# A change to a kernel

A Trainium2 kernel in raw Bass. Each change is traced through the code before it is run; then its result is given, and at the end why.

## The inputs

From the reference program:

~~~python
kernel_name = 'mk_seq_postln_d1_jaxref_r8_88bb48'
~~~

The reference program's inputs, by name, type and shape:

~~~text
L0_attn_X: float32 [8, 256, 256]
L0_attn_ln_g: float32 [256]
L0_attn_ln_b: float32 [256]
L0_attn_Wq: float32 [256, 256]
L0_attn_bq: float32 [256]
L0_attn_Wk: float32 [256, 256]
L0_attn_bk: float32 [256]
L0_attn_Wv: float32 [256, 256]
L0_attn_bv: float32 [256]
L0_attn_Wo: float32 [256, 256]
L0_attn_bo: float32 [256]
L0_ffn_gate_w: float32 [64, 256]
L0_ffn_gate_up_proj: float32 [64, 256, 192]
L0_ffn_down_proj: float32 [64, 96, 256]
L0_ffn_shared_gate_w: float32 [192, 256]
L0_ffn_shared_up_w: float32 [192, 256]
L0_ffn_shared_down_w: float32 [256, 192]
~~~

## The kernel

This version passes the check below. Parts that the changes do not touch are left out, as marked.

~~~python
from contextlib import ExitStack
import numpy as np
import concourse.bass as bass
from concourse import mybir
ALU = mybir.AluOpType
ACT = mybir.ActivationFunctionType
AX = mybir.AxisListType.X
F32 = mybir.dt.float32
BF16 = mybir.dt.bfloat16
U32 = mybir.dt.uint32
P = 128
D = 256
KD = D // P
NB = 8
S = 256
TILES = S // P
NT = NB * TILES
T = NB * S
NH = 16
DH = D // NH
HH = P // DH
E = 64
TOPK = 6
CAP = 64
FI = 96
SI = 2 * FI
NSLOT = E * CAP
NPAIR = E // 2
CLEARS = NSLOT // P // 8
EPS = 1e-5
Q_SCALE = DH ** -0.5
COPIES = ((0, 3), (3, 2), (5, 1))
STACK = 6 * DH
NEGMAX = 3
MASKED = -1e30
SENT = 2
C_PROB = D
C_SENT = C_PROB + E
C_TOKEN = C_SENT + SENT
ROW = C_TOKEN + 1
AWAY = 65536.0
CHOOSE_STEPS = 11
ROUTE_STEPS = 18
WRING = 8
GRING = 4
XRING = 8
XLEAD = 6
EXTRA = 8
SUMS = 4
RRING = 6
def moe_block_kernel(nc, io):
    with ExitStack() as ctx:
        def sb(name, shape, dt=F32):
            return ctx.enter_context(nc.sbuf_tensor(name, shape, dt))
        def sem(name):
            return ctx.enter_context(nc.semaphore(name))
        def sems(name, n):
            return [sem(f"{name}{i}") for i in range(n)]
        def dram(name, shape, dt=F32):
            return nc.dram_tensor(name, shape, dt, kind="Internal").ap()
        parts_d = dram("parts_d", (2, 4, 3, P, S), BF16)
        slots_d = dram("slots_d", (NSLOT, ROW))
        sums_d = dram("sums_d", (SUMS * T, D))
        ident = sb("ident", [P, P])
        ident_bf = sb("ident_bf", [P, P], BF16)
        before = sb("before", [P, P], BF16)
        ones_bf = sb("ones_bf", [P, P], BF16)
        upper = sb("upper", [P, P], BF16)
        lower = sb("lower", [P, P], BF16)
        slot_base = sb("slot_base", [P, TILES, E])
        neg_half = sb("neg_half", [P, TILES])
        sum_base = sb("sum_base", [P, 2])
        wq = sb("wq", [P, KD, D])
        wk = sb("wk", [P, KD, D])
        wv = sb("wv", [P, KD, D])
        wo = sb("wo", [P, NH // 4, D])
        wgate = sb("wgate", [P, KD, E + 2 * SI])
        wsd = sb("wsd", [FI, 2, D])
        cols = sb("cols", [P, 8])
        bias_row = sb("bias_row", [1, 2, D])
        bias_part = sb("bias_part", [1, 3, 2, D], BF16)
        bias_rest = sb("bias_rest", [1, 2, D])
        bias3 = sb("bias3", [3, 2, D], BF16)
        x_all = sb("x_all", [P, NT, D])
        stats1 = sb("stats1", [P, TILES, 6])
        mv1 = sb("mv1", [P, TILES, 2])
        ve1 = sb("ve1", [P, TILES])
        rstd1 = sb("rstd1", [P, TILES])
        xn = sb("xn", [P, TILES, D])
        xnT = sb("xnT", [P, KD, S])
        parts = sb("parts", [P, 4, 3, S], BF16)
        rest = sb("rest", [P, 4, S])
        qs = sb("qs", [P, 2, NH, S], BF16)
        ks = sb("ks", [P, 2, NH, S], BF16)
        vs = sb("vs", [P, 2, TILES, NH, 2 * DH])
        negmax = sb("negmax", [P, TILES, NH])
        negmax_rest = sb("negmax_rest", [P, TILES, NH])
        negmax_part = sb("negmax_part", [P, TILES, 3, NH], BF16)
        negmaxT = sb("negmaxT", [3 * NH, S], BF16)
        probs = sb("probs", [P, 2, 3 * 512])
        rowsum = sb("rowsum", [P, S])
        rinv = sb("rinv", [P, S])
        oT = sb("oT", [P, NH // 4, S])
        z = sb("z", [P, TILES, D])
        stats2 = sb("stats2", [P, TILES, 6])
        mv2 = sb("mv2", [P, TILES, 2])
        ve2 = sb("ve2", [P, TILES])
        rstd2 = sb("rstd2", [P, TILES])
        row = sb("row", [P, 2, TILES, ROW])
        x1T = sb("x1T", [P, KD, S])
        logits = sb("logits", [P, TILES, E])
        lmax = sb("lmax", [P, TILES])
        lexp = sb("lexp", [P, TILES, E])
        lsum = sb("lsum", [P, TILES])
        linv = sb("linv", [P, TILES])
        top8 = sb("top8", [P, TILES, 8])
        left = sb("left", [P, TILES, E + SENT])
        chosen = sb("chosen", [P, TILES, E], BF16)
        earlier = sb("earlier", [P, TILES, E], BF16)
        kept = sb("kept", [P, TILES, E])
        slot = sb("slot", [P, TILES, E])
        slots_of = sb("slots_of", [P, TILES, 8])
        away = sb("away", [P, TILES, 8])
        slot_idx = sb("slot_idx", [P, 2, TILES, 8], U32)
        hraw = sb("hraw", [P, NT, 2 * SI])
        wgu = sb("wgu", [P, WRING, 2, KD, 2 * FI])
        wdn = sb("wdn", [FI, WRING, 2, D])
        zeros = sb("zeros", [P, 4 * ROW])
        hT = sb("hT", [FI, 2, TILES, 2, P])
        gate = sb("gate", [P, 2, FI])
        hid = sb("hid", [P, 2, FI])
        hidT = sb("hidT", [FI, 2, P])
        no_token = sb("no_token", [P, 1])
        table = sb("table", [P, 1])
        dest_idx = sb("dest_idx", [P, GRING], U32)
        stats3 = sb("stats3", [P, 2, 6])
        mv3 = sb("mv3", [P, 2, 2])
        ve3 = sb("ve3", [P, 2])
        rstd3 = sb("rstd3", [P, 4])
        shift3 = sb("shift3", [P, 2])
        attend_flat = probs[:].rearrange("p a b -> p (a b)")
        gx = attend_flat[:, 0:XRING * ROW].rearrange("p (c r) -> p c r", c=XRING)
        eo = oT[:]
        gxT = z[:].rearrange("p i (k q) -> p i k q", k=KD)
        half_sum = xn[:]
        result = rest[:]
        weights_flat = wgu[:].rearrange("p n e k i -> p (n e k i)")
        sums = weights_flat[:, 0:RRING * SUMS * D].rearrange("p (c j d) -> p c j d", c=RRING, j=SUMS)
        places = []
        for n, flat in ((10, qs[:].rearrange("p a h t -> p (a h t)").bitcast(F32)),
                        (4, parts[:].rearrange("p m c t -> p (m c t)").bitcast(F32)),
                        (2, vs[:].rearrange("p a b h d -> p (a b h d)"))):
            width = KD * 2 * FI
            places += [flat[:, i * width:(i + 1) * width].rearrange("p (k i) -> p k i", k=KD) for i in range(n)]
        wdn_extra = ks[:].rearrange("p a h t -> p (a h t)").bitcast(F32).rearrange("p (n e d) -> p n e d", e=2, d=D)
        LATER_EXTRA = {**{c: c % WRING for c in range(2 * WRING, NPAIR - GRING) if c % WRING < GRING},
                       **{c: c % WRING - 1 for c in range(NPAIR - GRING + 1, NPAIR)}}
        def user_before(c):
            first = c in LATER_EXTRA and c - WRING not in LATER_EXTRA
            return LATER_EXTRA[c] if first else c - WRING
        LOADS = dict(zip((1, 3, 5, 7, 9, 11, 12, 14, 15, 17, 18, 20, 21, 23, 24, 25),
                         (*range(2 * WRING, 2 * WRING + GRING), *range(NPAIR - GRING + 1, NPAIR),
                          *range(2 * WRING + GRING, NPAIR - GRING + 1))))
        def gate_up_of(c, e):
            if c < EXTRA or c in LATER_EXTRA:
                return places[2 * LATER_EXTRA.get(c, c) + e]
            return wgu[:, c % WRING, e]
        def down_of(c):
            return wdn_extra[0:FI, LATER_EXTRA.get(c, c)] if c < EXTRA or c in LATER_EXTRA else wdn[:, c % WRING]
        psM = [ctx.enter_context(nc.psum_tensor(f"psM{i}", [P, 512], F32)) for i in range(2)]
        psE = [ctx.enter_context(nc.psum_tensor(f"psE{i}", [P, 512], F32)) for i in range(2)]
        psO = [ctx.enter_context(nc.psum_tensor(f"psO{i}", [P, 512], F32)) for i in range(2)]
        psG = [ctx.enter_context(nc.psum_tensor(f"psG{i}", [P, 512], F32)) for i in range(2)]
        y_bank = [psE[0], psE[1], psG[0], psG[1]]
        qk_bank = [psG[1], psO[0]]
        peak_bank = [psM[0], psM[1], psE[0], psE[1]]
        wq_in = sem("wq_in")
        wkv_in = sem("wkv_in")
        weights_in = sem("weights_in")
        small_in = sem("small_in")
        bias3_in = sem("bias3_in")
        filled = sem("filled")
        x_in = sems("x_in", 3)
        consts = sem("consts")
        pool_step = sem("pool_step")
        setup_v = sem("setup_v")
        route_init = sem("route_init")
        bias_split = sem("bias_split")
        stats1_done = sem("stats1_done")
        mv1_done = sem("mv1_done")
        ve1_done = sem("ve1_done")
        rstd1_done = sem("rstd1_done")
        xn_done = sem("xn_done")
        xT_ps = sem("xT_ps")
        xnT_done = sem("xnT_done")
        qk_ps = sem("qk_ps")
        part1_done = sem("part1_done")
        rest_done = sem("rest_done")
        part2_done = sem("part2_done")
        part3_done = sem("part3_done")
        v_ps = sem("v_ps")
        vs_done = sem("vs_done")
        parts_out = sems("parts_out", 2)
        stack_in = sems("stack_in", 2)
        peak_ps = sem("peak_ps")
        peak_read = sem("peak_read")
        negmax_step = sem("negmax_step")
        negmaxT_ps = sem("negmaxT_ps")
        negmaxT_done = sem("negmaxT_done")
        negmax_in = sems("negmax_in", 2)
        score_ps = sem("score_ps")
        exp_done = sem("exp_done")
        pv_ps = sem("pv_ps")
        rowsum_done = sem("rowsum_done")
        rinv_done = sem("rinv_done")
        oT_done = sem("oT_done")
        wo_ps = sem("wo_ps")
        z_done = sem("z_done")
        stats2_done = sem("stats2_done")
        mv2_done = sem("mv2_done")
        ve2_done = sem("ve2_done")
        rstd2_done = sem("rstd2_done")
        x1_done = sem("x1_done")
        x1T_ps = sem("x1T_ps")
        x1T_done = sem("x1T_done")
        gate_ps = sem("gate_ps")
        logits_done = sem("logits_done")
        hraw_done = sem("hraw_done")
        route_step = sem("route_step")
        lexp_done = sem("lexp_done")
        rank_ps = sem("rank_ps")
        rank_read = sem("rank_read")
        x1_kept = sem("x1_kept")
# ... lines 234 to 240 left out
        dest_cols = sem("dest_cols")
        slots_in = sems("slots_in", XRING)
        wexp_first = sems("wexp_first", EXTRA)
        wexp_last = sems("wexp_last", GRING - 1)
        wexp_in = sems("wexp_in", WRING)
        gT_ps = sem("gT_ps")
# ... lines 247 to 254 left out
        eo_high = sem("eo_high")
        dest_step = sem("dest_step")
        dest_done = sem("dest_done")
        eo_out = sems("eo_out", GRING)
        sums_in = sems("sums_in", RRING)
        half_done = sem("half_done")
# ... lines 261 to 268 left out
        def count(b, per, k):
            it, c = b
            v = per * c + k
            return v if it is None else it * (2 * per) + v
        def count_half(b, per, k):
            it, c = b
            v = per * (c // 2) + k
            return v if it is None else it * per + v
        def wait(eng, s, value):
            if isinstance(value, int) and value <= 0:
                return
            eng.wait_ge(s, value)
        def wait_alone(eng, s, value):
            if isinstance(value, int) and value <= 0:
                return
            eng.wait_ge(s, value)
            if not isinstance(value, int):
                eng.nop(nofuse=True)
        def later(b, n):
            return (b[0], b[1] + n)
        def par(b):
            return b[1] % 2
        def tile_of(b, t):
            return count(b, TILES, t)
        def run(eng, step):
            def at(it, i):
                step(*[(it, b) if 0 <= b < NB else None for b in (i + 1, i, i - 1, i - 2)])
            for i in range(-1, 2):
                at(None, i)
            with eng.Fori(0, 2) as it:
                for i in range(2, 4):
                    at(it, i)
            for i in range(NB - 2, NB + 2):
                at(None, i)
        H_GROUPS = ((0, 2), (2, NB - 1), (NB - 1, NB))
        def group_of(b):
            return [lo <= b[1] < hi for lo, hi in H_GROUPS].index(True)
        def last_seq(b):
            return b is not None and b[0] is None and b[1] == NB - 1
        def pair_steps(eng, step):
            for c in range(WRING + GRING):
                step((None, c))
            with eng.Fori(0, NPAIR // WRING - 2) as it:
                for c in range(WRING + GRING, 2 * WRING + GRING):
                    step((it, c))
            for c in range(NPAIR - GRING, NPAIR):
                step((None, c))
        def nth(p, per, k):
            it, c = p
            v = per * c + k
            return v if it is None else it * (WRING * per) + v
        def nth_slot(p, ring, per, k):
            it, c = p
            v = per * (c // ring) + k
            return v if it is None else it * (WRING // ring * per) + v
        block = ctx.enter_context(nc.Block())
        @block.sync
        def _(sp):
# ... lines 327 to 343 left out
            def write_parts(b):
                wait_alone(sp, stack_in[par(b)], count_half(b, 16 * 12, 0))
                wait_alone(sp, part3_done, count(b, 2, 2))
                sp.dma_start(parts_d[par(b)].rearrange("m c p t -> p (m c) t"),
                             parts[:].rearrange("p m c t -> p (m c) t")).then_inc(parts_out[par(b)], 16)
            gu_rows = io["gate_up"].rearrange("(n e) (k p) i -> n p e k i", e=2, p=P)
            dn_rows = io["down"].rearrange("(n e) i d -> n i e d", e=2)
            def load_weights(c, signal):
                for e in range(2):
                    sp.dma_start(gate_up_of(c, e), gu_rows[c, :, e]).then_inc(signal, 16)
                sp.dma_start(down_of(c), dn_rows[c]).then_inc(signal, 16)
            def stack(b):
                wait_alone(sp, parts_out[par(b)], count_half(b, 16, 16))
                wait_alone(sp, score_ps, count(b, 12, -12))
                src = parts_d[par(b)].rearrange("m c (d h) t -> m (c d) (h t)", h=HH)
                for m in range(2):
                    heads = slice(HH * m, HH * m + HH)
                    for part, (c0, n) in enumerate(COPIES):
                        sp.dma_start(qs[DH * c0:DH * (c0 + n), par(b), heads, :],
                                     src[m, 0:DH * n]).then_inc(stack_in[par(b)], 16)
                        sp.dma_start(ks[DH * c0:DH * (c0 + n), par(b), heads, :],
                                     src[2 + m, DH * part:DH * (part + 1)].unsqueeze(0).broadcast_to(
                                         (n, DH, HH * S))).then_inc(stack_in[par(b)], 16)
            def negmax_rows(b):
                wait_alone(sp, negmaxT_done, count(b, 1, 1))
                for c in range(3):
                    sp.dma_start(qs[STACK + c:STACK + c + 1, par(b)],
                                 negmaxT[NH * c:NH * (c + 1), :]).then_inc(negmax_in[par(b)], 16)
            def step(f, m, a, r):
                if m:
                    negmax_rows(m)
                if f:
                    write_parts(f)
                    stack(f)
                if f and f[0] is None and f[1] == NB - 1:
                    for c in range(EXTRA, EXTRA + WRING):
                        load_weights(c, wexp_in[c % WRING])
# ... lines 381 to 390 left out
            def load_pair(c):
                for used in (eo_low, eo_high, dest_done):
                    wait(sp, used, c - XRING + 1)
                sp.dma_start(gx[:, c % XRING], slot_rows[:, c]).then_inc(slots_in[c % XRING], 16)
            for c in range(XLEAD):
                load_pair(c)
            for p in range(NPAIR):
                if p + XLEAD < NPAIR:
                    load_pair(p + XLEAD)
                if p in LOADS:
                    c = LOADS[p]
                    sp.wait_ge(dn_ps, user_before(c) + 1)
                    load_weights(c, wexp_last[c - (NPAIR - GRING + 1)] if c > NPAIR - GRING else wexp_in[c % WRING])
            for c in range(GRING):
                sp.wait_ge(eo_out[c], 16 * NPAIR // GRING)
            sum_rows = sums_d.rearrange("(j n p) d -> n p j d", j=SUMS, p=P)
            for n in range(NT):
# ... lines 408 to 414 left out
        def _(pool):
            g = nc.gpsimd
            def power_in(b):
                wait_alone(pool, mv1_done, count(b, TILES, TILES))
                g.tensor_scalar(ve1[:], mv1[:, :, 1], EPS, None, ALU.add).then_inc(ve1_done, 1)
                wait(pool, ve1_done, count(b, 1, 1))
                g.tensor_tensor(rstd1[:], ve1[:], neg_half[:], ALU.pow).then_inc(rstd1_done, 1)
# ... lines 422 to 439 left out
            for i in range(2):
                g.iota(row[:, i, :, C_TOKEN], [[P, TILES]], base=1 + (i - 2) * S, channel_multiplier=1,
                       allow_small_or_imprecise_dtypes=True).then_inc(consts, 1)
            power_in((None, 0))
# ... lines 444 to 447 left out
            def background(b):
                wait_alone(pool, stack_in[par(b)], count_half(b, 16 * 12, 16 * 12))
                pool.dma_start(sums_flat[:, bass.ds(count(b, piece, 0), piece)].rearrange("p (n w) -> p n w", w=blank),
                               zeros[:, 0:blank].unsqueeze(1).broadcast_to((P, piece // blank, blank))
                               ).then_inc(filled, 16)
            def clear_slots(i):
                for n in range(CLEARS * i, CLEARS * (i + 1)):
                    pool.dma_start(slots_flat[:, n * 4 * ROW:(n + 1) * 4 * ROW], zeros[:]).then_inc(sent[n % 2], 16)
            def power_mid(b):
                wait_alone(pool, mv2_done, count(b, TILES, TILES))
                g.tensor_scalar(ve2[:], mv2[:, :, 1], EPS, None, ALU.add).then_inc(ve2_done, 1)
                wait(pool, ve2_done, count(b, 1, 1))
                g.tensor_tensor(rstd2[:], ve2[:], neg_half[:], ALU.pow).then_inc(rstd2_done, 1)
            def dispatch(b, t):
                if t == 0:
                    wait_alone(pool, sent[par(b)], count_half(b, 16 * 6 * TILES, 16 * CLEARS))
                    token = row[:, par(b), :, C_TOKEN]
                    g.tensor_scalar(token, token, float(2 * S), None, ALU.add).then_inc(dest_cols, 1)
                    wait_alone(pool, dest_cols, count(b, 1, 1))
                    wait_alone(pool, x1_done, count(b, TILES, TILES))
# ... lines 468 to 474 left out
            def step(f, m, a, r):
                if f and (f[0] is not None or f[1] > 0):
                    power_in(f)
                if m:
# ... lines 479 to 481 left out
                if r:
                    dispatch(r, 0)
                    dispatch(r, 1)
                if f and f[0] is None and f[1] < 2:
                    clear_slots(f[1])
                if f and f[0] is None and f[1] == 2:
                    for i in range(2):
                        pool.wait_ge(sent[i], 16 * CLEARS)
            run(pool, step)
            pool.wait_ge(filled, 16 * NB)
            def scatter(p):
                c = p[1] % GRING
                wait_alone(pool, eo_low, nth(p, 1, 1))
                wait_alone(pool, eo_high, nth(p, 1, 1))
                wait_alone(pool, dest_done, nth(p, 1, 1))
                if p[1] >= 2:
                    q = later(p, -2)
                    wait_alone(pool, eo_out[q[1] % GRING], nth_slot(q, GRING, 16, 16))
                g.indirect_dma_start(out=sums_d, out_offset=bass.IndirectOffsetOnAxis(
                    ap=dest_idx[:, c:c + 1], axis=0), in_=eo[:, c], in_offset=None,
                    bounds_check=SUMS * T - 1, oob_is_err=False, compute_op=ALU.add).then_inc(eo_out[c], 16)
            pair_steps(pool, scatter)
            for n in range(NT):
                i = n % 2
                pool.wait_ge(mv3_done, n + 1)
                g.tensor_scalar(ve3[:, i:i + 1], mv3[:, i, 1:2], EPS, None, ALU.add).then_inc(ve3_done, 1)
                pool.wait_ge(ve3_done, n + 1)
                g.tensor_tensor(rstd3[:, n % 4:n % 4 + 1], ve3[:, i:i + 1], neg_half[:, 0:1], ALU.pow).then_inc(
                    rstd3_done, 1)
        @block.scalar
        def _(act):
            s = nc.scalar
            act.wait_ge(small_in, 32)
            def transpose_out(b):
                wait(act, xT_ps, count(b, 1, 1))
                wait(act, v_ps, count(b, 1, 0))
                for k in range(KD):
                    s.activation(xnT[:, k], psM[0][:, k * S:(k + 1) * S], ACT.Identity,
                                 bias=cols[:, 2 + k:3 + k], scale=cols[:, k:k + 1]).then_inc(xnT_done, 1)
            def part1(b, i):
                if i == 0:
                    if b[0] is None and b[1] == 0:
                        act.wait_ge(setup_v, 3)
                    before_b = later(b, -1)
                    if before_b[0] is not None or before_b[1] >= 0:
                        wait(act, parts_out[par(before_b)], count_half(before_b, 16, 16))
                wait(act, qk_ps, count(b, 2, i + 1))
                for m in range(2):
                    s.activation(parts[:, 2 * i + m, 0], qk_bank[i][:, m * S:(m + 1) * S], ACT.Identity,
                                 bias=cols[:, 4 + 2 * i + m:5 + 2 * i + m]).then_inc(part1_done, 1)
            def part2(b, i):
                wait(act, rest_done, count(b, 4, 2 * i + 2))
                s.copy(parts[:, 2 * i:2 * i + 2, 1], rest[:, 2 * i:2 * i + 2]).then_inc(part2_done, 1)
            def values(b):
                wait(act, v_ps, count(b, 1, 1))
                wait(act, pv_ps, count(b, 4, -4))
                s.copy(vs[:, par(b), :, :, 0:DH],
                       psG[1][:].rearrange("p (t h d) -> p t h d", t=TILES, h=NH)).then_inc(vs_done, 1)
            def exponents(b, lo, hi):
                for u in range(lo, hi):
                    grp, j = divmod(u, 3)
                    wait(act, score_ps, count(b, 12, u + 1))
                    if j == 0:
                        wait(act, pv_ps, count(b, 4, max(grp - 1, 0)))
                    s.activation(probs[:, grp % 2, 512 * j:512 * (j + 1)], psE[u % 2][:],
                                 ACT.Exp).then_inc(exp_done, 1)
            def negmax_out(b):
                wait(act, negmaxT_ps, count(b, 1, 1))
                prev = later(b, -1)
                if prev[0] is not None or prev[1] >= 0:
                    wait(act, negmax_in[par(prev)], count_half(prev, 48, 48))
                s.copy(negmaxT[:], psO[1][0:3 * NH, 0:S // 2].bitcast(BF16)).then_inc(negmaxT_done, 1)
            def x1T_out(b):
                wait(act, x1T_ps, count(b, 1, 1))
                wait(act, gate_ps, count(b, 2, 0))
                s.copy(x1T[:].rearrange("p k t -> p (k t)"), psG[0][:]).then_inc(x1T_done, 1)
            def gate_out(b):
                for t in range(TILES):
                    wait(act, gate_ps, count(b, 2, t + 1))
                    wait(act, route_step, count(b, ROUTE_STEPS, 0))
                    s.copy(logits[:, t], psG[1 - t][:, 0:E]).then_inc(logits_done, 1)
                    s.copy(hraw[:, bass.ds(tile_of(b, t), 1)].rearrange("p o n -> p (o n)"),
                           psG[1 - t][:, E:E + 2 * SI]).then_inc(hraw_done, 1)
            def keep_x1(b):
                wait(act, x1_done, count(b, TILES, TILES))
                s.copy(x_all[:, bass.ds(tile_of(b, 0), TILES)], row[:, par(b), :, 0:D]).then_inc(x1_kept, 1)
            def router_exp(b):
                wait(act, route_step, count(b, ROUTE_STEPS, 2))
                s.activation(lexp[:], lexp[:], ACT.Exp).then_inc(lexp_done, 1)
            def shared_silu(n):
                lo, hi = H_GROUPS[n]
                act.wait_ge(hraw_done, TILES * hi)
                gates_of = hraw[:, TILES * lo:TILES * hi, 0:SI]
                s.activation(gates_of, gates_of, ACT.Silu).then_inc(h_silu, 1)
            def shared_T(b):
                wait(act, hT_ps, count(b, 1, 1))
                wait(act, sd_ps, count(b, 1, -1))
                s.copy(hT[:, par(b)].rearrange("p t c q -> p (t c q)"), psM[par(b)][0:FI, :]).then_inc(hT_done, 1)
# ... lines 580 to 619 left out
            def rows_T(p):
                i = p[1] % 2
                wait(act, gT_ps, nth(p, 1, 1))
                wait(act, gu_ps, nth(p, 1, -1))
                s.copy(gxT[:, i].rearrange("p k q -> p (k q)"), psG[i][:, 0:D]).then_inc(gT_done, 1)
            def gates(p):
                i = p[1] % 2
                wait(act, gu_ps, nth(p, 1, 1))
                wait(act, hid_done, nth(p, 1, -1))
                s.activation(gate[:, i], psO[i][:, 0:FI], ACT.Silu).then_inc(silu_done, 1)
            def outputs_high(p):
                i, c = p[1] % 2, p[1] % GRING
                wait(act, dn_ps, nth(p, 1, 1))
                wait(act, eo_out[c], nth_slot(p, GRING, 16, 0))
                s.activation(eo[CAP:2 * CAP, c], psE[i][CAP:2 * CAP, 0:D], ACT.Copy,
                             scale=gx[CAP:2 * CAP, p[1] % XRING, bass.ds(nth(p, 2, C_PROB + 1), 1)]).then_inc(eo_high, 1)
            rows_T((None, 0))
            rows_T((None, 1))
            gates((None, 0))
            def pair(p):
                last = p[0] is None and p[1] >= NPAIR - 2
                if not last:
                    rows_T(later(p, 2))
                if not (last and p[1] == NPAIR - 1):
                    gates(later(p, 1))
                outputs_high(p)
            pair_steps(act, pair)
# ... lines 647 to 655 left out
        def _(dve):
            v = nc.vector
            def x_tiles(b, t=None):
                if t is None:
                    return x_all[:, bass.ds(tile_of(b, 0), TILES)]
                return x_all[:, bass.ds(tile_of(b, t), 1)].rearrange("p o d -> p (o d)")
            def stats_in(b):
                wait(dve, x_in[min(b[1], 2)], 16)
                for t in range(TILES):
                    v.bn_stats(stats1[:, t], x_tiles(b, t)).then_inc(stats1_done, 1)
                wait_alone(dve, stats1_done, count(b, TILES, TILES))
                for t in range(TILES):
                    v.bn_aggr(mv1[:, t], stats1[:, t]).then_inc(mv1_done, 1)
# ... lines 669 to 672 left out
            for i in range(2):
                for e in range(2):
                    v.memset(sum_base[CAP * e:CAP * (e + 1), i:i + 1], float((2 * i + e) * T - 1)).then_inc(
                        route_init, 1)
            v.memset(row[:, :, :, C_SENT:C_SENT + SENT], 2.0).then_inc(rank_read, 1)
            dve.wait_ge(small_in, 32)
            v.tensor_scalar(cols[:, 4:6], cols[:, 4:6], Q_SCALE, None, ALU.mult).then_inc(setup_v, 1)
            rest_row = bias_rest[:]
            v.tensor_copy(bias_part[:, 0], bias_row[:]).then_inc(bias_split, 1)
# ... lines 682 to 691 left out
            dve.wait_ge(wq_in, 16)
            v.tensor_scalar(wq[:], wq[:], Q_SCALE, None, ALU.mult).then_inc(setup_v, 1)
            def norm_in(b):
                wait(dve, rstd1_done, count(b, 1, 1))
                wait(dve, xT_ps, count(b, 1, 0))
                for t in range(TILES):
                    v.tensor_scalar(xn[:, t], x_tiles(b, t), mv1[:, t, 0:1], rstd1[:, t:t + 1],
                                    ALU.subtract, ALU.mult).then_inc(xn_done, 1)
            def rest_of(b, i):
                for m in range(2):
                    mm = 2 * i + m
                    wait(dve, part1_done, count(b, 4, 2 * i + 2))
                    v.scalar_tensor_tensor(rest[:, mm], qk_bank[i][:, m * S:(m + 1) * S],
                                           cols[:, 4 + mm:5 + mm], parts[:, mm, 0], ALU.add,
                                           ALU.subtract).then_inc(rest_done, 1)
            def part3(b, i):
                wait(dve, part2_done, count(b, 2, i + 1))
                two = slice(2 * i, 2 * i + 2)
                v.tensor_tensor(parts[:, two, 2], rest[:, two], parts[:, two, 1], ALU.subtract).then_inc(part3_done, 1)
            def maxima(b, lo, hi):
                for u in range(lo, hi):
                    wait(dve, peak_ps, count(b, 12, u + 1))
                    if u < 4:
                        out, src = negmax[:, 0, 4 * u:4 * u + 4], peak_bank[u % 4][:].rearrange("p (h k) -> p h k", h=4)
                    else:
                        w = u - 4
                        out, src = negmax[:, 1, 2 * w:2 * w + 2], peak_bank[u % 4][:].rearrange("p (h k) -> p h k", h=2)
                    v.tensor_reduce(out, src, AX, ALU.max, negate=True).then_inc(peak_read, 1)
            def negmax_split(b):
                wait(dve, peak_read, count(b, 12, 12))
                wait(dve, negmaxT_ps, count(b, 1, 0))
                v.tensor_copy(negmax_part[:, :, 0], negmax[:]).then_inc(negmax_step, 1)
                wait(dve, negmax_step, count(b, 4, 1))
                v.tensor_tensor(negmax_rest[:], negmax[:], negmax_part[:, :, 0], ALU.subtract).then_inc(
                    negmax_step, 1)
                wait(dve, negmax_step, count(b, 4, 2))
                v.tensor_copy(negmax_part[:, :, 1], negmax_rest[:]).then_inc(negmax_step, 1)
                wait(dve, negmax_step, count(b, 4, 3))
                v.tensor_tensor(negmax_part[:, :, 2], negmax_rest[:], negmax_part[:, :, 1],
                                ALU.subtract).then_inc(negmax_step, 1)
            SUM_ROWS = [DH + i % DH for i in range(2 * DH)]
            def normalise(b, grp):
                if grp == 0:
                    wait_alone(dve, wo_ps, count(b, 1, 0))
                wait_alone(dve, pv_ps, count(b, 4, grp + 1))
                v.stream_shuffle(rowsum[:], psO[grp % 2][:, 0:S], SUM_ROWS).then_inc(rowsum_done, 1)
                wait(dve, rowsum_done, count(b, 4, grp + 1))
                v.reciprocal(rinv[:], rowsum[:]).then_inc(rinv_done, 1)
                wait(dve, rinv_done, count(b, 4, grp + 1))
                v.tensor_tensor(oT[:, grp], psO[grp % 2][:, 0:S], rinv[:], ALU.mult).then_inc(oT_done, 1)
            def norm_mid(b):
                wait(dve, wo_ps, count(b, 1, 1))
                v.tensor_tensor(z[:], psG[0][:].rearrange("p (t d) -> p t d", t=TILES), x_tiles(b),
                                ALU.add).then_inc(z_done, 1)
                wait(dve, z_done, count(b, 1, 1))
                for t in range(TILES):
                    v.bn_stats(stats2[:, t], z[:, t]).then_inc(stats2_done, 1)
                wait_alone(dve, stats2_done, count(b, TILES, TILES))
                for t in range(TILES):
                    v.bn_aggr(mv2[:, t], stats2[:, t]).then_inc(mv2_done, 1)
            def norm_mid_end(b):
                wait(dve, rstd2_done, count(b, 1, 1))
                wait(dve, sent[par(b)], count_half(b, 16 * 6 * TILES, 16 * CLEARS))
                wait(dve, x1_kept, count(b, 1, -1))
                for t in range(TILES):
                    v.tensor_scalar(row[:, par(b), t, 0:D], z[:, t], mv2[:, t, 0:1], rstd2[:, t:t + 1],
                                    ALU.subtract, ALU.mult).then_inc(x1_done, 1)
            def route_signals(b, done):
                def chained(ins):
                    done[0] += 1
                    ins.then_inc(route_step, 1)
                    wait_alone(dve, route_step, count(b, ROUTE_STEPS, done[0]))
                def loose(ins):
                    done[0] += 1
                    ins.then_inc(route_step, 1)
                return chained, loose
            def choose(b):
                r = row[:, par(b)]
                chained, loose = route_signals(b, [0])
                wait(dve, logits_done, count(b, TILES, TILES))
                chained(v.reduce_max(lmax[:], logits[:], AX))
                loose(v.tensor_tensor(lexp[:], logits[:], lmax[:].unsqueeze(2).broadcast_to((P, TILES, E)),
                                      ALU.subtract))
                wait(dve, lexp_done, count(b, 1, 1))
                chained(v.reduce_sum(lsum[:], lexp[:], AX))
                chained(v.reciprocal(linv[:], lsum[:]))
                chained(v.tensor_tensor(r[:, :, C_PROB:C_PROB + E], lexp[:],
                                        linv[:].unsqueeze(2).broadcast_to((P, TILES, E)), ALU.mult))
                loose(v.max(top8[:, 0], r[:, 0, C_PROB:C_SENT + SENT]))
                chained(v.max(top8[:, 1], r[:, 1, C_PROB:C_SENT + SENT]))
                loose(v.match_replace(left[:, 0], top8[:, 0], r[:, 0, C_PROB:C_SENT + SENT], -1.0))
                chained(v.match_replace(left[:, 1], top8[:, 1], r[:, 1, C_PROB:C_SENT + SENT], -1.0))
                chained(v.tensor_scalar(chosen[:], left[:, :, 0:E], 0.0, None, ALU.is_lt))
                loose(v.tensor_tensor(earlier[:, 1], earlier[:, 0], chosen[:, 0], ALU.add))
            def read_ranks(b):
                _, loose = route_signals(b, [CHOOSE_STEPS])
                wait(dve, rank_ps, count(b, 1, 1))
                rank = psG[1][:, 0:TILES * E].rearrange("p (t e) -> p t e", t=TILES)
                loose(v.scalar_tensor_tensor(kept[:], rank, float(CAP), chosen[:], ALU.is_lt, ALU.mult))
                v.tensor_tensor(slot[:], rank, slot_base[:], ALU.add).then_inc(rank_read, 1)
            def place(b):
                chained, loose = route_signals(b, [CHOOSE_STEPS + 1])
                wait_alone(dve, rank_read, count(b, 1, 2))
                loose(v.tensor_tensor(earlier[:, 0], earlier[:, 1], chosen[:, 1], ALU.add))
                chained(v.tensor_tensor(slot[:], slot[:], kept[:], ALU.mult))
                loose(v.max(slots_of[:, 0], slot[:, 0]))
                chained(v.max(slots_of[:, 1], slot[:, 1]))
                chained(v.tensor_scalar(away[:], slots_of[:], 0.0, AWAY, ALU.is_equal, ALU.mult))
                loose(v.scalar_tensor_tensor(slot_idx[:, par(b)], slots_of[:], -1.0, away[:],
                                             ALU.add, ALU.add))
            def shared_hidden(n):
                lo, hi = H_GROUPS[n]
                rows = hraw[:, TILES * lo:TILES * hi]
                dve.wait_ge(h_silu, n + 1)
                v.tensor_tensor(rows[:, :, 0:SI], rows[:, :, 0:SI], rows[:, :, SI:2 * SI], ALU.mult).then_inc(h_done, 1)
            def shared_out(b):
                wait(dve, x1_kept, count(b, 1, 1))
                wait(dve, sd_ps, count(b, 1, 1))
                v.tensor_tensor(x_tiles(b), psE[par(b)][:].rearrange("p (t d) -> p t d", t=TILES), x_tiles(b),
                                ALU.add).then_inc(sh_done, 1)
            def step(f, m, a, r):
                if f:
                    if f[0] is not None or f[1] > 0:
                        stats_in(f)
                if r:
                    choose(r)
                if f:
                    norm_in(f)
                if f and f[0] is None and f[1] == 0:
                    v.memset(ks[STACK:STACK + NEGMAX], 1.0).then_inc(setup_v, 1)
                if a:
                    for grp in range(3):
                        normalise(a, grp)
                if r:
                    read_ranks(r)
                if a:
                    normalise(a, 3)
                if last_seq(a):
                    shared_hidden(0)
                if m:
                    maxima(m, 0, 4)
                if f:
                    rest_of(f, 0)
                if r:
                    place(r)
                if a:
                    norm_mid(a)
                if m:
                    maxima(m, 4, 6)
                if a:
                    norm_mid_end(a)
                if last_seq(a):
                    shared_hidden(1)
                    shared_out((None, 0))
                    shared_out((None, 1))
                if m:
                    maxima(m, 6, 12)
                    negmax_split(m)
                if f:
                    rest_of(f, 1)
                    part3(f, 0)
                    part3(f, 1)
            dve.wait_ge(route_init, 5)
            dve.wait_ge(rank_read, 1)
            run(dve, step)
            shared_out((None, 2))
            shared_hidden(2)
            for b in range(3, NB):
                shared_out((None, b))
            def destinations(p):
                c = p[1] % GRING
                rows = gx[:, p[1] % XRING]
                wait_alone(dve, slots_in[p[1] % XRING], nth_slot(p, XRING, 16, 16))
                v.tensor_scalar(no_token[:], rows[:, C_TOKEN:C_TOKEN + 1], 0.0, AWAY, ALU.is_equal,
                                ALU.mult).then_inc(dest_step, 1)
                wait_alone(dve, dest_step, nth(p, 1, 1))
                wait_alone(dve, eo_out[c], nth_slot(p, GRING, 16, 0))
                v.scalar_tensor_tensor(dest_idx[:, c:c + 1], rows[:, C_TOKEN:C_TOKEN + 1],
                                       sum_base[:, p[1] % 2:p[1] % 2 + 1], no_token[:], ALU.add,
                                       ALU.add).then_inc(dest_done, 1)
            def hidden(p):
                i = p[1] % 2
                wait(dve, silu_done, nth(p, 1, 1))
                wait(dve, hidT_ps, nth(p, 1, -1))
                v.tensor_tensor(hid[:, i], psO[i][:, FI:2 * FI], gate[:, i], ALU.mult).then_inc(hid_done, 1)
            def hidden_T(p):
                i = p[1] % 2
                wait(dve, hidT_ps, nth(p, 1, 1))
                wait(dve, dn_ps, nth(p, 1, -1))
                v.tensor_copy(hidT[:, i], psM[i][0:FI, 0:P]).then_inc(hidT_done, 1)
            def outputs_low(p):
                i, c = p[1] % 2, p[1] % GRING
                wait(dve, dn_ps, nth(p, 1, 1))
                wait(dve, eo_out[c], nth_slot(p, GRING, 16, 0))
                v.tensor_scalar(eo[0:CAP, c], psE[i][0:CAP, 0:D],
                                gx[0:CAP, p[1] % XRING, bass.ds(nth(p, 2, C_PROB), 1)], None, ALU.mult).then_inc(eo_low, 1)
            destinations((None, 0))
            hidden((None, 0))
            def pair(p):
                last = p[0] is None and p[1] == NPAIR - 1
                hidden_T(p)
                if not last:
                    hidden(later(p, 1))
                outputs_low(p)
                if not last:
                    destinations(later(p, 1))
            pair_steps(dve, pair)
            def shift(n):
                i = n % 2
                dve.wait_ge(rstd3_done, n + 1)
                wait(dve, result_done, n - 1)
                v.tensor_scalar(shift3[:, i:i + 1], mv3[:, i, 0:1], rstd3[:, n % 4:n % 4 + 1], -1.0, ALU.mult,
                                ALU.mult).then_inc(shift3_done, 1)
            def half(n):
                i, c = n % 2, n % RRING
                dve.wait_ge(sums_in[c], 16 * (n // RRING + 1))
                wait(dve, y_ps, n - 1)
                v.tensor_tensor(half_sum[:, i], sums[:, c, 2], sums[:, c, 3], ALU.add).then_inc(half_done, 1)
            half(0)
            for n in range(NT):
                i = n % 2
                if n < NT - 1:
                    half(n + 1)
                dve.wait_ge(y_ps, n + 1)
                v.bn_stats(stats3[:, i], y_bank[n % 4][:, 0:D]).then_inc(stats3_done, 1)
                dve.wait_ge(stats3_done, n + 1)
                v.bn_aggr(mv3[:, i], stats3[:, i]).then_inc(mv3_done, 1)
                if n:
                    shift(n - 1)
            shift(NT - 1)
        @block.tensor
        def _(pe):
            mm = nc.tensor.matmul
            pe.wait_ge(consts, 9)
            def transpose_in(b):
                wait(pe, xn_done, count(b, TILES, TILES))
                wait(pe, peak_read, count(b, 12, -12))
                for k in range(KD):
                    for t in range(TILES):
                        ins = nc.tensor.transpose(psM[0][:, k * S + t * P:k * S + (t + 1) * P],
                                                  xn[:, t, k * P:(k + 1) * P], ident[:])
                ins.then_inc(xT_ps, 1)
            def project(b, i, a, r):
                if i == 0:
                    if b[0] is None and b[1] == 0:
                        pe.wait_ge(setup_v, 5)
                        pe.wait_ge(wkv_in, 32)
                        pe.wait_ge(bias3_in, 48)
                    wait(pe, xnT_done, count(b, KD, KD))
                    if r:
                        wait(pe, rank_read, count(r, 1, 2))
                    else:
                        wait(pe, vs_done, count(b, 1, 0))
                elif not a:
                    wait(pe, rest_done, count(b, 4, 0))
                w, bank = (wq, wk)[i], qk_bank[i]
                for m in range(2):
                    for k in range(KD):
                        ins = mm(bank[:, m * S:(m + 1) * S], w[:, k, m * P:(m + 1) * P], xnT[:, k],
                                 start=k == 0, stop=k == KD - 1)
                ins.then_inc(qk_ps, 1)
            def values(b):
                wait(pe, rest_done, count(b, 4, 2))
                for t in range(TILES):
                    for k in range(KD):
                        mm(psG[1][:, t * D:(t + 1) * D], xnT[:, k, t * P:(t + 1) * P], wv[:, k],
                           start=k == 0, stop=False)
                    ins = mm(psG[1][:, t * D:(t + 1) * D], ones_bf[0:3, :], bias3[:, 0], start=False, stop=True)
                ins.then_inc(v_ps, 1)
            def peak(b, lo, hi, f=None):
                i = par(b)
                if lo == 0:
                    wait(pe, stack_in[i], count_half(b, 16 * 12, 16 * 12))
                    if b[0] is None and b[1] == 0:
                        pe.wait_ge(setup_v, 6)
                    if f:
                        wait(pe, xnT_done, count(f, KD, KD))
                for u in range(lo, hi):
                    wait(pe, peak_read, count(b, 12, max(u - 3, 0)))
                    bank = peak_bank[u % 4]
                    if u < 4:
                        for j in range(4):
                            mm(bank[:, j * P:(j + 1) * P], qs[0:STACK, i, 4 * u + j, 0:P],
                               ks[0:STACK, i, 4 * u + j, 0:P], start=j == 0, stop=False, skip_group_check=True)
                        out, mask = bank[:].rearrange("p (h k) -> p h k", h=4), (P, 4, P)
                    else:
                        for j in range(2):
                            mm(bank[:, j * S:(j + 1) * S], qs[0:STACK, i, 2 * (u - 4) + j, P:S],
                               ks[0:STACK, i, 2 * (u - 4) + j, :], start=j == 0, stop=False,
                               skip_group_check=True)
                        out, mask = bank[:].rearrange("p (h k) -> p h k", h=2)[:, :, P:S], (P, 2, P)
                    mm(out, ident_bf[:], upper[:].unsqueeze(1).broadcast_to(mask), start=False, stop=True,
                       skip_group_check=True).then_inc(peak_ps, 1)
            def negmax_T(b, a):
                wait_alone(pe, negmax_step, count(b, 4, 4))
                if not a:
                    wait(pe, negmaxT_done, count(b, 1, 0))
                for t in range(TILES):
                    ins = nc.tensor.transpose(psO[1][0:3 * NH, t * P // 2:(t + 1) * P // 2].bitcast(BF16),
                                              negmax_part[:, t].rearrange("p c h -> p (c h)"), ident_bf[:])
                ins.then_inc(negmaxT_ps, 1)
            def scores(b, u):
                i = par(b)
                grp, j = divmod(u, 3)
                if u == 0:
                    wait(pe, negmax_in[i], count_half(b, 48, 48))
                wait(pe, exp_done, count(b, 12, max(u - 1, 0)))
                for n in range(2 if j < 2 else 4):
# ... lines 1000 to 1006 left out
            def weighted(b, grp):
                i, bank = par(b), psO[grp % 2]
                if grp == 0:
                    wait(pe, vs_done, count(b, 1, 1))
                    if b[0] is not None or b[1] + 2 <= NB:
                        wait(pe, rest_done, count(b, 4, 8))
                wait(pe, exp_done, count(b, 12, 3 * grp + 3))
# ... lines 1014 to 1022 left out
            def out_project(b, t):
                if t == 0:
                    if b[0] is None and b[1] == 0:
                        pe.wait_ge(weights_in, 16 * 6)
                    wait(pe, oT_done, count(b, 4, 4))
# ... lines 1028 to 1034 left out
            def x1_T(b):
                wait(pe, x1_done, count(b, TILES, TILES))
                for k in range(KD):
                    for t in range(TILES):
                        ins = nc.tensor.transpose(psG[0][:, k * S + t * P:k * S + (t + 1) * P],
                                                  row[:, par(b), t, k * P:(k + 1) * P], ident[:])
                ins.then_inc(x1T_ps, 1)
            def gate_project(b, f, r):
                wait(pe, x1T_done, count(b, 1, 1))
                if f:
                    wait(pe, vs_done, count(f, 1, 1))
                elif r:
                    wait(pe, rank_read, count(r, 1, 2))
                for t in range(TILES):
                    for k in range(KD):
                        ins = mm(psG[1 - t][:, 0:E + 2 * SI], x1T[:, k, t * P:(t + 1) * P], wgate[:, k],
                                 start=k == 0, stop=k == KD - 1)
                    ins.then_inc(gate_ps, 1)
            def rank(b):
                wait(pe, route_step, count(b, ROUTE_STEPS, CHOOSE_STEPS))
                wait(pe, hraw_done, count(b, TILES, 1))
                out = psG[1][:, 0:TILES * E]
                mm(out, before[:], chosen[:].rearrange("p t e -> p (t e)"), start=True, stop=False)
                mm(out, ones_bf[:], earlier[:].rearrange("p t e -> p (t e)"), start=False,
                   stop=True).then_inc(rank_ps, 1)
            def shared_T(b):
                if b[1] == 0:
                    pe.wait_ge(peak_read, 12 * NB)
                    pe.wait_ge(exp_done, 12 * NB)
                pe.wait_ge(h_done, group_of(b) + 1)
                wait(pe, hT_done, count(b, 1, -1))
                for t in range(TILES):
                    for c in range(2):
                        ins = nc.tensor.transpose(psM[par(b)][0:FI, (2 * t + c) * P:(2 * t + c + 1) * P],
                                                  hraw[:, TILES * b[1] + t, c * FI:(c + 1) * FI], ident[:])
                ins.then_inc(hT_ps, 1)
            def shared_down(b):
                wait(pe, hT_done, count(b, 1, 1))
                wait(pe, sh_done, count(b, 1, -1))
                for t in range(TILES):
                    for c in range(2):
                        ins = mm(psE[par(b)][:, t * D:(t + 1) * D], hT[:, par(b), t, c], wsd[:, c], start=c == 0,
                                 stop=c == 1)
                ins.then_inc(sd_ps, 1)
            def step(f, m, a, r):
                if a:
                    for u in range(12):
                        scores(a, u)
                        if u in (4, 7, 10):
                            weighted(a, (u - 4) // 3)
                        if u == 4 and f:
                            transpose_in(f)
                        if u == 7 and r:
                            rank(r)
                    weighted(a, 3)
# ... lines 1090 to 1142 left out
            def rows_T(p):
                i, c = p[1] % 2, p[1] % XRING
                wait(pe, slots_in[c], nth_slot(p, XRING, 16, 16))
                wait(pe, gT_done, nth(p, 1, -1))
                for k in range(KD):
                    ins = nc.tensor.transpose(psG[i][:, k * P:(k + 1) * P], gx[:, c, k * P:(k + 1) * P], ident[:])
                ins.then_inc(gT_ps, 1)
            def gate_up(p):
                i, c = p[1] % 2, p[1]
                if c < EXTRA:
                    pe.wait_ge(wexp_first[c], 48)
                elif c > NPAIR - GRING:
                    pe.wait_ge(wexp_last[c - (NPAIR - GRING + 1)], 48)
                else:
                    wait(pe, wexp_in[c % WRING], nth_slot(p, WRING, 48, 0))
                wait(pe, gT_done, nth(p, 1, 1))
                wait(pe, hid_done, nth(p, 1, -1))
                for k in range(KD):
                    for e in range(2):
# ... lines 1162 to 1164 left out
            def hidden_T(p):
                i = p[1] % 2
                wait(pe, hid_done, nth(p, 1, 1))
                wait(pe, hidT_done, nth(p, 1, -1))
                nc.tensor.transpose(psM[i][0:FI, 0:P], hid[:, i], ident[:]).then_inc(hidT_ps, 1)
            def down(p):
                i, c = p[1] % 2, p[1]
                wait(pe, hidT_done, nth(p, 1, 1))
                wait(pe, eo_low, nth(p, 1, -1))
                wait(pe, eo_high, nth(p, 1, -1))
                for e in range(2):
                    ins = mm(psE[i][CAP * e:CAP * (e + 1), 0:D], hidT[:, i, CAP * e:CAP * (e + 1)], down_of(c)[:, e],
                             start=True, stop=True)
                ins.then_inc(dn_ps, 1)
# ... lines 1179 to 1181 left out
            def pair(p):
                last = p[0] is None and p[1] >= NPAIR - 2
                if not last:
                    rows_T(later(p, 2))
                hidden_T(p)
                if not (last and p[1] == NPAIR - 1):
                    gate_up(later(p, 1))
                down(p)
            pair_steps(pe, pair)
            pe.wait_ge(gT_done, NPAIR)
            pe.wait_ge(eo_low, NPAIR)
            pe.wait_ge(eo_high, NPAIR)
            for n in range(NT):
                c, y = n % RRING, y_bank[n % 4][:, 0:D]
# ... lines 1196 to 1202 left out
def kernel(**inputs):
# ... lines 1204 to 1206 left out
    def by_feature(w):
        return w.reshape(-1, 2, HH, DH).transpose(0, 1, 3, 2).reshape(-1, D)
    def halves(x):
        return x.reshape(2, P).T
# ... lines 1211 to 1226 left out
    io = {name: nc.dram_tensor("in_" + name, x.shape, mybir.dt.from_np(x.dtype), kind="ExternalInput").ap()
          for name, x in arrays.items()}
    io["out"] = nc.dram_tensor("out", (NB, S, D), F32, kind="ExternalOutput").ap()
# ... lines 1230 to 1233 left out
~~~

## The check

Each version is built for the chip and then run in the instruction-level simulator with its race detector on. The run must end, and the outputs must be finite and agree with the reference within bounds. A version can fail by a data race, a semaphore race, a deadlock, NaN or inf, wrong values, a read of memory that it has not written, or a refusal by the build. The simulator fills memory that was never written with NaN and refuses most reads of bytes that still belong to an earlier tile. The race detector takes semaphore waits and drains, with what follows from them, as order. Queue order serves between TensorE's matmuls and transposes, except in the row-tile case below; on another engine it does not order a compute instruction's write after an earlier compute instruction's read, whatever the distance. It also counts as data races, when nothing orders them, two engines on one PSUM bank and 32-partition quadrant, reads included; two matmuls from different row tiles of one tiling mode into one bank and quadrant; and two Pool instructions in which different Q7 cores both read or both write the same 16 partitions, the cores being counted from each operand's start partition. A wait on an engine's compute instruction covers its earlier compute instructions. Most reads of SBUF or PSUM bytes last written under another tensor's name are refused, padding included.

## Change 1, to the kernel above

~~~diff
--- before.py
+++ after.py
@@ -130,7 +130,7 @@
         gate = sb("gate", [P, 2, FI])
         hid = sb("hid", [P, 2, FI])
         hidT = sb("hidT", [FI, 2, P])
-        no_token = sb("no_token", [P, 1])
+        no_token = sb("no_token", [P, 2])
         table = sb("table", [P, 1])
         dest_idx = sb("dest_idx", [P, GRING], U32)
         stats3 = sb("stats3", [P, 2, 6])
@@ -858,16 +858,19 @@
             shared_hidden(2)
             for b in range(3, NB):
                 shared_out((None, b))
+            def empty_slots(p):
+                rows = gx[:, p[1] % XRING]
+                wait_alone(dve, slots_in[p[1] % XRING], nth_slot(p, XRING, 16, 16))
+                wait_alone(dve, dest_done, nth(p, 1, -1))
+                v.tensor_scalar(no_token[:, p[1] % 2:p[1] % 2 + 1], rows[:, C_TOKEN:C_TOKEN + 1], 0.0, AWAY, ALU.is_equal,
+                                ALU.mult).then_inc(dest_step, 1)
             def destinations(p):
                 c = p[1] % GRING
                 rows = gx[:, p[1] % XRING]
-                wait_alone(dve, slots_in[p[1] % XRING], nth_slot(p, XRING, 16, 16))
-                v.tensor_scalar(no_token[:], rows[:, C_TOKEN:C_TOKEN + 1], 0.0, AWAY, ALU.is_equal,
-                                ALU.mult).then_inc(dest_step, 1)
                 wait_alone(dve, dest_step, nth(p, 1, 1))
                 wait_alone(dve, eo_out[c], nth_slot(p, GRING, 16, 0))
                 v.scalar_tensor_tensor(dest_idx[:, c:c + 1], rows[:, C_TOKEN:C_TOKEN + 1],
-                                       sum_base[:, p[1] % 2:p[1] % 2 + 1], no_token[:], ALU.add,
+                                       sum_base[:, p[1] % 2:p[1] % 2 + 1], no_token[:, p[1] % 2:p[1] % 2 + 1], ALU.add,
                                        ALU.add).then_inc(dest_done, 1)
             def hidden(p):
                 i = p[1] % 2
@@ -885,17 +888,17 @@
                 wait(dve, eo_out[c], nth_slot(p, GRING, 16, 0))
                 v.tensor_scalar(eo[0:CAP, c], psE[i][0:CAP, 0:D],
                                 gx[0:CAP, p[1] % XRING, bass.ds(nth(p, 2, C_PROB), 1)], None, ALU.mult).then_inc(eo_low, 1)
-            destinations((None, 0))
             hidden((None, 0))
             def pair(p):
-                last = p[0] is None and p[1] == NPAIR - 1
                 hidden_T(p)
-                if not last:
+                if p[0] is not None or p[1] > 0:
+                    outputs_low(later(p, -1))
+                empty_slots(p)
+                if p[0] is not None or p[1] < NPAIR - 1:
                     hidden(later(p, 1))
-                outputs_low(p)
-                if not last:
-                    destinations(later(p, 1))
+                destinations(p)
             pair_steps(dve, pair)
+            outputs_low((None, NPAIR - 1))
             def shift(n):
                 i = n % 2
                 dve.wait_ge(rstd3_done, n + 1)
~~~

### Trace

1. The hunks, in order.
 - `no_token` grows from `[P, 1]` to `[P, 2]`.
 - `destinations` is split. `empty_slots(p)` takes the `slots_in` wait, a new wait on `dest_done` at `nth(p, 1, -1)` and the write of `no_token[:, p%2]` with its `dest_step` increment. `destinations` keeps the `dest_step` and `eo_out` waits and reads `no_token[:, p%2]`.
 - The DVE prologue loses `destinations((None, 0))`. `pair(p)` becomes `hidden_T(p)`, `outputs_low(p-1)`, `empty_slots(p)`, `hidden(p+1)`, `destinations(p)`. `outputs_low((None, NPAIR - 1))` follows the loop.

2. Space and operands. The allocated SBUF tensors come to about 207,820 bytes per partition: about 154,920 through `hraw`, then wgu 24,576, wdn 16,384, zeros 5,168, hT 4,096, the three gate/hid tensors 2,560 and about 120 for the rest. The Trainium skill's SBUF page gives about 208 KiB usable, which leaves about 5 KB. The growth is 4 bytes. The new column starts at byte 4, a multiple of the fp32 size. All three inputs of the `scalar_tensor_tensor` (gx, `sum_base`, `no_token`) start at partition 0, so no quadrant mismatch appears. Both columns are written under the name `no_token` before being read.

3. The helper arithmetic. `nth(p, 1, k)` is `c + k` plus `it * 8`. So `nth(p,1,1)` is p+1, and `nth(p,1,-1)` is p-1, meaning that item p-2 is complete. In the loop, c runs 12..19 with it = 0, 1 (pairs 12..27), then 28..31.

4. Is `no_token` safe in two columns? `empty_slots(p)` overwrites the column that `destinations(p-2)` read.
 - p = 0 and 1: the wait values are -1 and 0, so they are skipped; there is no earlier reader.
 - p = 2: `dest_done >= 1`, so `destinations(0)` has finished.
 - p = 13 (it 0): `dest_done >= 12`, so `destinations(11)` has finished.
 - p = 31: `>= 30`, so `destinations(29)` has finished.

 The read after write is held by `wait_alone(dve, dest_step, nth(p, 1, 1))`; only `empty_slots` increments `dest_step`, giving p+1 after p. Both directions are closed by semaphores rather than by queue order.

5. Does moving the `slots_in` wait expose a read of gx? `destinations(p)` reads `rows` after `empty_slots(p)` waited on the same engine. `outputs_low(p-1)` reads slot (p-1)%8, waited for in `empty_slots(p-1)`, one pair earlier. For p = 1 that is `empty_slots(0)` in pair 0, value 16. For p = 20 it is pair 19: 16*(19//8)+16 = 48 with it = 0, the third load of slot 3. The last `outputs_low(31)` follows `empty_slots(31)`.

6. Can SP refill a slot that is still being read? `load_pair(c)` waits for `eo_low`, `eo_high` and `dest_done` at c-7, meaning item c-8 is complete in all three. `dest_done` covers the earlier DVE instruction `empty_slots(c-8)`; `eo_low` covers the later `outputs_low(c-8)`. The increment of `slots_in` for c therefore comes after the DVE wait for c-8, so that wait cannot be met by the wrong load.

7. `hidden(0)` used to follow the `slots_in[0]` wait. It reads `psO[0]` and `gate[:, 0]`, held by `silu_done >= 1`, and writes `hid`, which is not aliased. Nothing it touches needs the removed wait.

8. Is `outputs_low(p-1)` correct with the shifted pair? `later((it,12), -1)` is (it, 11): psE[1], eo column 3, gx slot 3, probability column 256+22+16*it. For it = 0 that is pair 11, for it = 1 pair 19, whose slot is also 3 and column 294 = 256+38. The `eo_out[3]` wait is 16*2 + 32*it, so scatters 3 and 7 are complete before pair 11. At c = 28 the item is (None, 27), the pair just left by the loop. After the loop, 31 waits `dn_ps >= 32` and `eo_out[3] >= 112`, seven scatters.

9. PSUM hazard from the delay. `outputs_low(p-1)` reads psE[(p-1)%2] on partitions 0..63. The next writer is `down(p+1)`, which waits `eo_low >= p`, and that is `outputs_low(p-1)`. In between, `down(p)` uses the other bank. The ACT reader stays on partitions 64..127, other quadrants.

10. Does the later `eo_low` close a cycle with PE? `down(p)` needs `eo_low >= p-1`, that is `outputs_low(p-2)`, issued in DVE pair p-1. `hidden_T(p)` on DVE needs `hidT_ps >= p+1` and `dn_ps >= p-1`. PE `hidden_T(p)` needs `hid_done >= p+1`, from `hidden(p)` in DVE pair p-1, and precedes `down(p)`. `outputs_low(p-1)` needs `dn_ps >= p`; PE issues `down(p-1)` before `hidden_T(p)`.
 - p = 0: `hidden(0)`, PE `hidden_T(0)`, DVE `hidden_T(0)`, `down(0)`, then `outputs_low(0)` in pair 1. Every arrow goes backwards in time.
 - The seam lines 1179 to 1181 and part of `gate_up` are left out; the printed waits are enough for this order.

11. `destinations(p)` at the end of pair p: it waits for scatter p-4 (`eo_out[c]`), which needs `outputs_low(p-4)`, now in DVE pair p-3, `destinations(p-4)` in pair p-4, and `eo_high` p-3 from ACT. All come earlier. At p = 4, scatter 0 needs `eo_low >= 1`, from pair 1. The `dest_idx` column is free by that wait. Pool's `scatter(p)` waits for `dest_done` p+1 and `eo_low` p+1; the final `outputs_low(31)` releases scatter 31.

12. SP's later progress. Iteration k issues `load_pair(k+6)` after `eo_low >= k-1`, which comes from DVE pair k-1. PE `rows_T(p+2)` needs `load_pair(p+2)`, issued at iteration p-4, needing `eo_low >= p-5`: available from pair p-5. The `LOADS` waits keep at or below `dn_ps >= k`: iteration 1 wants 1, iteration 14 (c = 20, user 12) wants 13, iteration 25 (c = 28, user 20) wants 21. Weights 27 go out at iteration 24, after `eo_low >= 23`; that needs pair 23, not `gate_up(27)`. No cycle.

13. Tail: `half(0)` waits `sums_in`, which SP loads only after all `eo_out` counts, so after `outputs_low(31)`. PE waits `eo_low >= 32` before its output part, and this value is reached.

14. Weighing. No fault was found. The riskiest new access is the write of `no_token[:, p%2]` two pairs after its reader, closed by `wait_alone(dve, dest_done, nth(p, 1, -1))`. Next is the deferred read of psE, closed by the `eo_low` wait in `down`. The remaining uncertainty lies in the left-out lines. The version is expected to pass.

Verdict before the run: it passes the check (chance of passing: 90 in 100).

### Result

The version passed the check.

## Why change 1 passed

A near version failed with a data race:

~~~text
RaceCondition: Single-core race (core 0)
WRITE(no_token) without proper synchronization with prior op READ(no_token) which is DVE instruction #561, but this WRITE is only synchronized with DVE instructions through #560.
Prior Instruction I-3207 : DVE TensorScalarPtr wait:S[dest_step]>=1 out=[dt.uint32@dest_idx_set:[[4, 128], [1, 1]]] in=[dt.float32@probs_set+322:[[3072, 128], [1, 1]], dt.float32@sum_base_set:[[2, 128], [1, 1]], dt.float32@no_token_set:[[1, 128], [1, 1]]] op0=AluOpType.add reverse0=False op1=AluOpType.add reverse1=False apply_transpose=False is_tensor_scalar_addr=False is_scalar_tensor_tensor=True is_tensor_tensor_scan=False negate_second_output=False  update:S[dest_done]++1
[cut]
~~~

From that version to this one:

~~~diff
--- before.py
+++ after.py
@@ -131,5 +131,5 @@
         hid = sb("hid", [P, 2, FI])
         hidT = sb("hidT", [FI, 2, P])
-        no_token = sb("no_token", [P, 1])
+        no_token = sb("no_token", [P, 2])
         table = sb("table", [P, 1])
         dest_idx = sb("dest_idx", [P, GRING], U32)
@@ -862,5 +862,6 @@
                 rows = gx[:, p[1] % XRING]
                 wait_alone(dve, slots_in[p[1] % XRING], nth_slot(p, XRING, 16, 16))
-                v.tensor_scalar(no_token[:], rows[:, C_TOKEN:C_TOKEN + 1], 0.0, AWAY, ALU.is_equal,
+                wait_alone(dve, dest_done, nth(p, 1, -1))
+                v.tensor_scalar(no_token[:, p[1] % 2:p[1] % 2 + 1], rows[:, C_TOKEN:C_TOKEN + 1], 0.0, AWAY, ALU.is_equal,
                                 ALU.mult).then_inc(dest_step, 1)
             def destinations(p):
@@ -870,5 +871,5 @@
                 wait_alone(dve, eo_out[c], nth_slot(p, GRING, 16, 0))
                 v.scalar_tensor_tensor(dest_idx[:, c:c + 1], rows[:, C_TOKEN:C_TOKEN + 1],
-                                       sum_base[:, p[1] % 2:p[1] % 2 + 1], no_token[:], ALU.add,
+                                       sum_base[:, p[1] % 2:p[1] % 2 + 1], no_token[:, p[1] % 2:p[1] % 2 + 1], ALU.add,
                                        ALU.add).then_inc(dest_done, 1)
             def hidden(p):
~~~

The easiest place to break is the reuse of `no_token`. The deciding rule is the check's own, shown in the message: DVE queue order does not order a write after an earlier read. The Trainium skill's VectorE page denies that the drain makes a same-engine read-after-write safe; it does not settle this write-after-read.

In the near version `empty_slots(1)` rewrote the single column that `destinations(0)` read. The message's read waits `dest_step>=1` at gx offset 322, so it is `destinations(0)`, instruction #561. #560 is likely `hidden(1)`: the write's strongest cover is `hidden_T(1)` waiting `hidT_ps`, which reaches back only through `hid_done`. `outputs_low(0)`'s `dn_ps` rests on the older `hidden_T(0)`.

With `no_token[:, p[1] % 2:p[1] % 2 + 1]`, `empty_slots(p)` meets only the reader `destinations(p-2)`. `wait_alone(dve, dest_done, nth(p, 1, -1))` covers exactly that reader. The `hidT_ps` wait of `hidden_T(p)` also reaches past it through `hidden(p)`, so the second column is what decides; either line without the other was not run.

In the original, `outputs_low(p)` stood between `destinations(p)` and the next write. Its `dn_ps` wait went through `hidT_done` of `hidden_T(p)`, issued after that read.

On a chip. No chip run of this version is shown, and a pass in the simulator leaves that open.

The trace in hindsight. The forecast was right. Step 4 decided it: p = 2 waits for 1, p = 13 for 12 and p = 31 for 30, each covering the reader two pairs back. Step 4 leaves out that the `hidT_ps` wait already covers that reader and what protected the original. Step 10 leaned on printed waits around left-out lines. The run settles, for the simulator, the doubts on refilled gx slots, the delayed psE read, the SP load order and the left-out lines.

To carry over. When a scratch write on the Vector engine moves ahead of waits that stood between it and the previous read, find the newest earlier instruction that the remaining waits cover. If that falls short of the reader, check that the number of buffers and the lag of any added wait match.
